# A change to a kernel

A Trainium2 kernel in raw Bass. Each change is traced through the code before it is run; then its result is given, and at the end why.

## The inputs

From the reference program:

~~~python
kernel_name = 'mk_dlrm_tower_d1_rec_r8_418a2e'
~~~

The reference program's inputs, by name, type and shape:

~~~text
dense_ctx: float32 [2048, 16]
ids: int32 [2048, 32]
tbl_0: float32 [1000, 16]
tbl_1: float32 [125000, 16]
tbl_2: float32 [12500, 16]
tbl_3: float32 [1000, 16]
tbl_4: float32 [1000, 16]
tbl_5: float32 [1250, 16]
tbl_6: float32 [125000, 16]
tbl_7: float32 [125000, 16]
tbl_8: float32 [12500, 16]
tbl_9: float32 [1000, 16]
tbl_10: float32 [125000, 16]
tbl_11: float32 [12500, 16]
tbl_12: float32 [1250, 16]
tbl_13: float32 [12500, 16]
tbl_14: float32 [1250, 16]
tbl_15: float32 [125000, 16]
tbl_16: float32 [1250, 16]
tbl_17: float32 [12500, 16]
tbl_18: float32 [1000, 16]
tbl_19: float32 [1250, 16]
tbl_20: float32 [1000, 16]
tbl_21: float32 [1000, 16]
tbl_22: float32 [12500, 16]
tbl_23: float32 [125000, 16]
tbl_24: float32 [12500, 16]
tbl_25: float32 [12500, 16]
tbl_26: float32 [125000, 16]
tbl_27: float32 [1000, 16]
tbl_28: float32 [12500, 16]
tbl_29: float32 [1250, 16]
tbl_30: float32 [1000, 16]
tbl_31: float32 [1250, 16]
W_top1: float32 [208, 512]
b_top1: float32 [512]
W_top2: float32 [512, 256]
b_top2: float32 [256]
W_top3: float32 [256, 1]
L0_rec_W0: float32 [32, 32, 64]
L0_rec_W1: float32 [32, 64, 64]
L0_rec_W2: float32 [32, 64, 64]
~~~

## The kernel

This version passes the check below.

~~~python
from contextlib import ExitStack
import concourse.bass as bass
from concourse import mybir
import numpy as np
ALU = mybir.AluOpType
ACT = mybir.ActivationFunctionType
AX_X = mybir.AxisListType.X
F32 = mybir.dt.float32
I32 = mybir.dt.int32
P = 128
FIELDS = 32
DIM = 16
K = 64
BATCH = 2048
Q = P // FIELDS
SB = 64
STEPS = BATCH // SB
COLS = SB * DIM
BLK = COLS // 2
XI = COLS // Q // DIM
TILES = BATCH // P
C0 = 5
CP = C0 - 1
CL = FIELDS * K // P
NT = CL // 2
NA = CP
POOL_CHUNK = NT - 1
CD = CL - 1
RING = 10
SP_QUADS, ACT_QUADS = (0, 1), (2, 3)
ALL_QUADS = 0, 2, 1, 3
H1, H2 = 512, 256
DENSE = 16
TOP = K + DENSE
GROUPS_L1 = [(0, 3), (3, 2), (5, 2), (8, 3), (11, 3), (14, 2)]
GROUPS_L2 = [(0, 2), (2, 3), (5, 2), (8, 3), (11, 1), (12, 2), (14, 2)]
GROUPS_LAST = [(0, 2), (2, 3), (5, 2), (8, 3), (11, 1), (12, 2), (14, 1), (15, 1)]
A_USED = CD - (NT - NA)
POOL_AFTER_L1, POOL_AFTER_L2 = 9, 11
POOL_AFTER_L1_OF_0, POOL_AFTER_L2_OF_0 = 1, 14
L0_AFTER = 3
L0_OF_1_AFTER = 10, 13
L0_OF_2_AFTER = 7
DVE_L0_OF_2_BEFORE = 2
GATHERED_BEFORE, THEN = 44, 4
LAST_GROUP = TILES // 2
MLP_AFTER = 5
BUSY_BETWEEN, BUSY_BEHIND = 2, 4
BUSY_AT_END = 2, 1
LAST_PAIR_AFTER = {1: 0, 9: 1}, {4: 2, 12: 3}
def mlp_part_of_turn(s):
    group, part = divmod(s - 4, 4)
    return (group, part) if s >= 4 and (group, part) != (0, 3) else None
def mlp_before(group):
    return 3 + 4 * (group - 1) if group > 0 else 0
def mlp_until(s):
    group, part = divmod(max(0, s - 4), 4)
    return 0 if s < 4 else 3 if (group, part) == (0, 3) else mlp_before(group) + part + 1
def tiles_of(group):
    return slice(max(0, 2 * group - 1), min(2 * group + 1, TILES))
def z_cols(t):
    return slice((t + 1) % 2 * P, ((t + 1) % 2 + 1) * P)
def gathers_before(s):
    return min(GATHERED_BEFORE + XI * s, XI * STEPS)
def sums_by_act(s):
    return s >= 4
def stored(s):
    return 32 * (s + 2)
def l0_by_dve(s):
    return min(2 * CP * (s + 1), 5 * CP)
def l0_by_pool(s):
    return CP * (s - 1) - CP // 2
def of_block(x, b):
    return x.rearrange("p (h b n) -> p b h n", h=2, b=2)[:, b]
def halves(acc):
    return acc.rearrange("p (h n) -> p h n", h=2)
def dve_slot(c):
    return c if c < POOL_CHUNK else c - 1
def dve_from(s, layer):
    if layer == 1:
        return max(0, 2 * CD * s - CD)
    return min(2 * CD * (s + 1), 2 * CD * STEPS - CD)
def pool_from(s, layer):
    if layer == 1:
        return max(0, 2 * s - 1)
    return min(2 * s + 2, 2 * STEPS - 1)
def build_kernel(nc, ids, table, first_row, dense_t, w0_mh, w0_hm, w1, w2, w_top1, b_top1, w_top2,
                 b_top2, w_top3, scratch, y):
    with ExitStack() as ctx:
        def sb(name, shape, dt=F32):
            return ctx.enter_context(nc.sbuf_tensor(name, shape, dt))
        def psum(name, shape, dt=F32):
            return ctx.enter_context(nc.psum_tensor(name, shape, dt))
        def sem(name):
            return ctx.enter_context(nc.semaphore(name))
        ids_s = sb("ids_s", [P, STEPS * XI], I32)
        first_s = sb("first_s", [P, 1], I32)
        x_rows = sb("x_rows", [P, 2, XI * DIM])
        spread = sb("spread", [P, 3, NT, COLS])
        q_tile = sb("q_tile", [P, COLS])
        p_dve = sb("p_dve", [P, RING, COLS])
        p_pool = sb("p_pool", [P, COLS])
        x_s = sb("x_s", [P, 2, COLS])
        p_l0 = sb("p_l0", [P, C0, COLS])
        out_l = sb("out_l", [P, 3, BLK])
        z = sb("z", [P, 2, 3, 2, SB // 2])
        z_all = sb("z_all", [P, 2, 2 * P])
        h1 = sb("h1", [P, H1 // P, 2 * P])
        h2 = h1[:, 0:H2 // P, :]
        y_row = h1[0:1, H2 // P, :]
        w0_b = sb("w0_b", [P, CP, K])
        w0_s = sb("w0_s", [P, C0, K])
        w1_s = sb("w1_s", [P, CL, K])
        w2_s = sb("w2_s", [P, CL, K])
        wt1 = sb("wt1", [P, 2, H1])
        wt2 = sb("wt2", [P, H1 // P, H2])
        small = sb("small", [P, (H1 + 2 * H2) // P])
        bt1, bt2, wt3 = small[:, 0:H1 // P], small[:, H1 // P:(H1 + H2) // P], small[:, (H1 + H2) // P:]
        acc0 = psum("acc0", [P, BLK])
        acc1 = [psum(f"acc1_{u}", [P, BLK]) for u in range(2)]
        acc2 = psum("acc2", [P, BLK])
        xa = psum("xa", [P, COLS])
        xb = psum("xb", [P, COLS])
        ids_loaded = sem("ids_loaded")
        ids_rest_loaded = sem("ids_rest_loaded")
        w_loaded = sem("w_loaded")
        ids_ready = sem("ids_ready")
        w0_ready = sem("w0_ready")
        gathered = [sem(f"gathered{u}") for u in range(2)]
        x_stored = sem("x_stored")
        half_stored_by_act = sem("half_stored_by_act")
        q_loaded = sem("q_loaded")
        half_gathered = [[sem(f"half{b}_of_step{s}_gathered") for b in range(2)] for s in range(2)]
        half_q_loaded = [[sem(f"half{b}_of_step{s}_q_loaded") for b in range(2)] for s in range(2)]
        half_a_loaded = [[sem(f"half{b}_of_step{s}_a_loaded") for b in range(2)] for s in range(2)]
        a_loaded = [sem(f"a_loaded{u}") for u in range(3)]
        b_loaded = [sem(f"b_loaded{u}") for u in range(3)]
        l0_made = sem("l0_made")
        l0_made_by_dve = sem("l0_made_by_dve")
        squares_made = sem("squares_made")
        l0_used = sem("l0_used")
        dve_made = sem("dve_made")
        dve_used = sem("dve_used")
        pool_made = sem("pool_made")
        pool_used = sem("pool_used")
        x1s_ready = sem("x1s_ready")
        x2s_ready = sem("x2s_ready")
        x1a_ready = sem("x1a_ready")
        x1b_ready = sem("x1b_ready")
        x2a_ready = sem("x2a_ready")
        x2b_ready = sem("x2b_ready")
        out_ready = [sem(f"out{n}_ready") for n in range(3)]
        z_made = [sem(f"z{n}_made") for n in range(3)]
        z_moved = sem("z_moved")
        dense_loaded = sem("dense_loaded")
        mlp_made = sem("mlp_made")
        mlp_done = sem("mlp_done")
        y_stored = sem("y_stored")
        CONSTS = [
            (w0_s[:], w0_mh.rearrange("(c p) k -> p c k", p=P)),
            (w0_b[:], w0_hm.rearrange("(c p) k -> p c k", p=P)),
            (w1_s[:], w1.rearrange("(c p) k -> p c k", p=P)),
            (w2_s[:], w2.rearrange("(c p) k -> p c k", p=P)),
            (wt2[:], w_top2.rearrange("(c p) n -> p c n", p=P)),
            (wt3, w_top3), (bt1, b_top1), (bt2, b_top2),
            (wt1[:, 0, :], w_top1[0:P]), (wt1[0:TOP, 1, :], w_top1[P:]),
        ]
        LOADED = 16 * len(CONSTS)
        FIRST_IDS = 2 * XI
        block = ctx.enter_context(nc.Block())
        def store_half_by(engine, s, b, signal):
            engine.wait_ge(half_gathered[s][b], 16 * XI // 2)
            n = XI // 2 * DIM
            for first in 0, FIELDS:
                dst = scratch[s, first:first + FIELDS, b * BLK:(b + 1) * BLK].rearrange(
                    "m (j n) -> m j n", j=Q)
                engine.dma_start(dst, x_rows[:, s, b * n:(b + 1) * n]).then_inc(signal, 16)
        def load_tiles_by(engine, s, first_tile, n, quads, signal):
            for q in quads:
                o = Q * first_tile + q + 1
                first = scratch[s, o:o + 1, :]
                src = bass.AP(first.tensor, first.offset, [[COLS, FIELDS], [Q * COLS, n], [1, COLS]])
                engine.dma_start(spread[q * FIELDS:(q + 1) * FIELDS, s % 3, first_tile:first_tile + n, :],
                                 src).then_inc(signal, 16)
        def load_half_by(engine, s, b, quads):
            cols = slice(b * BLK, (b + 1) * BLK)
            for q in quads:
                engine.dma_start(q_tile[q * FIELDS:(q + 1) * FIELDS, cols],
                                 scratch[s, 0:FIELDS, cols]).then_inc(half_q_loaded[s][b], 16)
            for i, n, signal in ((0, NA, half_a_loaded[s][0]),) if b == 0 else \
                    ((0, NA // 2, half_a_loaded[s][1]), (NA // 2, NA - NA // 2, a_loaded[s])):
                for q in quads:
                    o = Q * i + q + 1
                    first = scratch[s, o:o + 1, cols]
                    src = bass.AP(first.tensor, first.offset, [[COLS, FIELDS], [Q * COLS, n], [1, BLK]])
                    engine.dma_start(spread[q * FIELDS:(q + 1) * FIELDS, s, i:i + n, cols],
                                     src).then_inc(signal, 16)
        @block.sync
        def _(sp):
            def store_x(s):
                sp.wait_ge(gathered[s % 2], 16 * XI * (s // 2))
                for first in 0, FIELDS:
                    dst = scratch[s, first:first + FIELDS, :].rearrange("m (j n) -> (m j) n", j=Q)
                    sp.dma_start(dst, x_rows[:, s % 2, :]).then_inc(x_stored, 16)
            def load_half(s, b, quads):
                load_half_by(sp, s, b, quads)
            def load_a(s):
                if s >= 3:
                    sp.wait_ge(dve_made, dve_from(s - 3, 2) + A_USED)
                sp.wait_ge(x_stored, stored(s))
                load_tiles_by(sp, s, 0, NA, ALL_QUADS, a_loaded[s % 3])
            def load_b(s, quads):
                if s >= 3:
                    sp.wait_ge(dve_made, dve_from(s - 3, 2) + CD)
                    sp.wait_ge(pool_made, pool_from(s - 3, 2) + 1)
                load_tiles_by(sp, s, NA, NT - NA, quads, b_loaded[s % 3])
            def q_is_free(s):
                if s >= 1:
                    sp.wait_ge(l0_made_by_dve, l0_by_dve(s - 1))
                    sp.wait_ge(squares_made, 2 * s)
                if s >= 3:
                    sp.wait_ge(l0_made, l0_by_pool(s - 1))
            def load_q(s):
                q_is_free(s)
                for q in ALL_QUADS:
                    sp.dma_start(q_tile[q * FIELDS:(q + 1) * FIELDS, :],
                                 scratch[s, 0:FIELDS, :]).then_inc(q_loaded, 16)
            sp.dma_start(ids_s[:, 0:FIRST_IDS], ids[:, 0:FIRST_IDS]).then_inc(ids_loaded, 16)
            sp.dma_start(first_s[:], first_row).then_inc(ids_loaded, 16)
            sp.dma_start(ids_s[:, FIRST_IDS:], ids[:, FIRST_IDS:]).then_inc(ids_rest_loaded, 16)
            for dst, src in CONSTS:
                sp.dma_start(dst, src).then_inc(w_loaded, 16)
            for b in range(2):
                store_half_by(sp, 0, b, x_stored)
                sp.wait_ge(x_stored, 32 * (b + 1))
                load_half(0, b, SP_QUADS)
            load_b(0, SP_QUADS)
            store_half_by(sp, 1, 0, x_stored)
            sp.wait_ge(x_stored, 96)
            q_is_free(1)
            load_half(1, 0, ALL_QUADS)
            sp.wait_ge(half_stored_by_act, 32)
            load_half(1, 1, SP_QUADS)
            load_b(1, SP_QUADS)
            store_x(2)
            sp.wait_ge(x_stored, stored(2))
            load_q(2)
            load_a(2)
            for s in range(2, STEPS):
                load_b(s, ALL_QUADS)
                if s + 1 < STEPS:
                    store_x(s + 1)
                    load_a(s + 1)
                    load_q(s + 1)
        @block.gpsimd
        def _(pool):
            def gather(n):
                s, i = divmod(n, XI)
                if n == 0:
                    pool.wait_ge(ids_ready, 1)
                if n == FIRST_IDS:
                    pool.wait_ge(ids_ready, 2)
                if i == 0 and s >= 2:
                    pool.wait_ge(x_stored, stored(s - 2))
                if i == 0 and s == 3:
                    pool.wait_ge(half_stored_by_act, 32)
                nc.gpsimd.indirect_dma_start(
                    out=x_rows[:, s % 2, i * DIM:(i + 1) * DIM], out_offset=None, in_=table,
                    in_offset=bass.IndirectOffsetOnAxis(ap=ids_s[:, n:n + 1], axis=0),
                ).then_inc(half_gathered[s][i * 2 // XI] if s < 2 else gathered[s % 2], 16)
            def first_layer_products(s):
                pool.wait_ge(q_loaded, 16 * Q * (s - 1))
                pool.wait_ge(a_loaded[s % 3], 16 * Q * (s // 3 + 1))
                pool.wait_ge(l0_used, 2 * s)
                if s == 2:
                    pool.wait_ge(l0_made_by_dve, l0_by_dve(2))
                q = q_tile[:].rearrange("p (o n) -> p o n", o=1).broadcast_to([P, 2, COLS])
                for c in (0, 2) if s > 2 else (2,):
                    nc.gpsimd.tensor_tensor(p_l0[:, c:c + 2, :], spread[:, s % 3, c:c + 2, :],
                                            q, ALU.mult).then_inc(l0_made, 2)
            def product(s, layer):
                n = pool_from(s, layer)
                pool.wait_ge(x1s_ready if layer == 1 else x2s_ready, s + 1)
                if layer == 1:
                    pool.wait_ge(b_loaded[s % 3], 16 * Q * (s // 3 + 1))
                if n > 0:
                    pool.wait_ge(pool_used, n)
                nc.gpsimd.tensor_tensor(p_pool[:], spread[:, s % 3, POOL_CHUNK, :], x_s[:, layer - 1, :],
                                        ALU.mult).then_inc(pool_made, 1)
            def gathers(first, end):
                for n in range(min(first, XI * STEPS), min(end, XI * STEPS)):
                    gather(n)
            gathers(0, 3 * XI)
            product(0, 1)
            gathers(3 * XI, 3 * XI + THEN)
            product(1, 1)
            gathers(3 * XI + THEN, gathers_before(1) + THEN)
            for s in range(1, STEPS):
                n = gathers_before(s)
                if s + 1 < STEPS:
                    first_layer_products(s + 1)
                if s > 1:
                    gathers(n, n + THEN)
                product(s - 1, 2)
                gathers(n + THEN, n + 2 * THEN if s > 1 else n + 3 * THEN)
                if s + 1 < STEPS:
                    product(s + 1, 1)
                gathers(n + 2 * THEN if s > 1 else n + 3 * THEN, n + XI)
            product(STEPS - 1, 2)
        @block.scalar
        def _(act):
            def relu_a(acc, signal):
                for b in range(2):
                    for to in 0, K:
                        last = nc.scalar.activation(of_block(xa[to:to + K, :], b),
                                                    halves(acc[b * K:(b + 1) * K, :]), ACT.Relu)
                last.then_inc(signal, 1)
            def relu_b(acc, signal):
                for b in range(2):
                    lo, hi = acc[b * K:b * K + FIELDS, :], acc[b * K + FIELDS:(b + 1) * K, :]
                    for q in range(Q):
                        last = nc.scalar.activation(of_block(xb[q * FIELDS:(q + 1) * FIELDS, :], b),
                                                    halves(hi if q % 2 == 0 else lo), ACT.Relu)
                last.then_inc(signal, 1)
            def relu_s(acc, layer, signal):
                for b in range(2):
                    for to in 0, K:
                        last = nc.scalar.activation(of_block(x_s[to:to + K, layer - 1, :], b),
                                                    halves(acc[b * K:(b + 1) * K, :]), ACT.Relu)
                last.then_inc(signal, 1)
            def squares(s):
                act.wait_ge(q_loaded, 16 * Q * (s - 1))
                act.wait_ge(l0_used, 2 * s)
                nc.scalar.activation(p_l0[:, CP, :], q_tile[:], ACT.Square).then_inc(squares_made, 2)
            def half_squares(s, b):
                act.wait_ge(half_q_loaded[s][b], 16 * Q)
                if s > 0:
                    act.wait_ge(l0_used, 2 * s)
                cols = slice(b * BLK, (b + 1) * BLK)
                nc.scalar.activation(p_l0[:, CP, cols], q_tile[:, cols], ACT.Square).then_inc(squares_made, 1)
            def x1_a(s):
                if s == 1:
                    act.wait_ge(dve_made, POOL_CHUNK)
                if s >= 2:
                    act.wait_ge(dve_made, dve_from(s - 2, 2) + POOL_CHUNK)
                act.wait_ge(l0_used, 2 * (s + 1))
                relu_a(acc0, x1a_ready)
            def x1_s(s):
                if s > 0:
                    act.wait_ge(pool_made, pool_from(s - 1, 1) + 1)
                relu_s(acc0, 1, x1s_ready)
            def out_0(s):
                if s > 0:
                    act.wait_ge(z_made[0], s)
                nc.scalar.activation(out_l[:, 0, :], acc0[:], ACT.Relu).then_inc(out_ready[0], 1)
            def sums_0(s, part):
                act.wait_ge(out_ready[0], s + 1)
                if part == 0 and s % 2 == 0:
                    act.wait_ge(z_moved, s // 2 - 1)
                for i in range(part * SB // 4, (part + 1) * SB // 4):
                    cols = out_l[:, 0, i * DIM:(i + 1) * DIM]
                    last = nc.scalar.activation(cols, cols, ACT.Relu,
                                                accum_out=z[:, s // 2 % 2, 0, s % 2, i:i + 1])
                if part == 1:
                    last.then_inc(z_made[0], 1)
            def x1_b(s):
                if s == 1:
                    act.wait_ge(dve_made, CD)
                if s >= 2:
                    act.wait_ge(dve_made, dve_from(s - 2, 2) + CD)
                relu_b(acc0, x1b_ready)
            def x2_a(s):
                act.wait_ge(dve_used, dve_from(s, 1) + CD)
                if s == 0:
                    act.wait_ge(pool_used, 1)
                if s + 1 < STEPS:
                    act.wait_ge(dve_made, dve_from(s + 1, 1) + POOL_CHUNK)
                else:
                    act.wait_ge(dve_made, dve_from(s - 1, 2) + POOL_CHUNK)
                relu_a(acc1[s % 2], x2a_ready)
            def x2_b(s):
                if s + 1 < STEPS:
                    act.wait_ge(dve_made, dve_from(s + 1, 1) + CD)
                else:
                    act.wait_ge(dve_made, dve_from(s - 1, 2) + CD)
                relu_b(acc1[s % 2], x2b_ready)
            def x2_s(s):
                if s > 0:
                    act.wait_ge(pool_made, pool_from(s - 1, 2) + 1)
                relu_s(acc1[s % 2], 2, x2s_ready)
            def out_1(s):
                if s > 0:
                    act.wait_ge(z_made[1], s)
                nc.scalar.activation(out_l[:, 1, :], acc1[s % 2][:], ACT.Relu).then_inc(out_ready[1], 1)
            def out_2(s):
                act.wait_ge(dve_used, dve_from(s, 2) + CD)
                if s > 0:
                    act.wait_ge(z_made[2], s)
                nc.scalar.activation(out_l[:, 2, :], acc2[:], ACT.Relu).then_inc(out_ready[2], 1)
            def move_sums(t, to, k, n):
                to_cols = z_all[to:to + K, k, z_cols(t)].rearrange("p (u h b i) -> p b u h i",
                                                                  u=2, h=2, b=2)
                for b in range(2):
                    last = nc.scalar.activation(
                        to_cols[:, b], z[b * K:(b + 1) * K, t % 2, n].rearrange("p u (h i) -> p u h i", h=2),
                        ACT.Copy)
                return last
            def move_z01(t):
                act.wait_ge(z_made[0], 2 * (t + 1))
                move_sums(t, 0, 0, 0)
                act.wait_ge(z_made[1], 2 * (t + 1))
                move_sums(t, K, 0, 1)
            def move_z2(t):
                act.wait_ge(z_made[2], 2 * (t + 1))
                move_sums(t, 0, 1, 2).then_inc(z_moved, 1)
            def load_dense(group):
                tiles = tiles_of(group)
                first, last = z_cols(tiles.start), z_cols(tiles.stop - 1)
                act.dma_start(z_all[K:TOP, 1, first.start:last.stop],
                              dense_t[:, tiles.start * P:tiles.stop * P]).then_inc(dense_loaded, 16)
            def evict(group, part, h, chunks, bias, n_cols):
                act.wait_ge(mlp_made, mlp_before(group) + part + 1)
                for i, n in enumerate(chunks):
                    last = nc.scalar.activation(h[:, n, 0:n_cols], acc0[:, i * n_cols:(i + 1) * n_cols], ACT.Relu,
                                                bias=bias[:, n:n + 1])
                last.then_inc(mlp_done, 1)
            def store_y(group, part, n_cols):
                n = mlp_before(group) + part + 1
                act.wait_ge(mlp_made, n)
                nc.scalar.activation(y_row[:, 0:n_cols], acc0[0:1, 0:n_cols], ACT.Copy).then_inc(mlp_done, 1)
                act.wait_ge(mlp_done, n)
                tiles = tiles_of(group)
                act.dma_start(y[:, tiles.start * P:tiles.stop * P], y_row[:, 0:n_cols]).then_inc(y_stored, 16)
            def mlp_pair(group, part):
                if part == 0:
                    evict(group, 0, h1, (0, 1), bt1, 2 * P)
                elif part == 1:
                    act.wait_ge(y_stored, 16 * group)
                    evict(group, 1, h1, (2, 3), bt1, 2 * P)
                    load_dense(group + 1)
                elif part == 2:
                    evict(group, 2, h2, (0, 1), bt2, 2 * P)
                else:
                    store_y(group, 3, 2 * P)
            def mlp_single(group, part):
                if part == 0:
                    if group > 0:
                        act.wait_ge(y_stored, 16 * group)
                    evict(group, 0, h1, range(H1 // P), bt1, P)
                    if group < LAST_GROUP:
                        load_dense(group + 1)
                elif part == 1:
                    evict(group, 1, h2, range(H2 // P), bt2, P)
                else:
                    store_y(group, 2, P)
            load_dense(0)
            for b in range(2):
                act.wait_ge(x_stored, 32 * (b + 1))
                load_half_by(act, 0, b, ACT_QUADS)
                if b == 1:
                    load_tiles_by(act, 0, NA, NT - NA, ACT_QUADS, b_loaded[0])
                half_squares(0, b)
            act.wait_ge(w_loaded, LOADED)
            x1_a(0)
            x1_s(0)
            out_0(0)
            for s in range(STEPS):
                x1_b(s)
                if s >= 2:
                    out_2(s - 2)
                if s >= 1:
                    x2_a(s - 1)
                if sums_by_act(s):
                    sums_0(s, 0)
                if s == 0:
                    store_half_by(act, 1, 1, half_stored_by_act)
                    half_squares(1, 0)
                    act.wait_ge(half_stored_by_act, 32)
                    load_half_by(act, 1, 1, ACT_QUADS)
                    load_tiles_by(act, 1, NA, NT - NA, ACT_QUADS, b_loaded[1])
                    half_squares(1, 1)
                if s > 1 and s + 1 < STEPS:
                    squares(s + 1)
                if mlp_part_of_turn(s):
                    group, part = mlp_part_of_turn(s)
                    (mlp_pair if group > 0 else mlp_single)(group, part)
                if s == STEPS - 1:
                    move_z01(TILES - 2)
                    move_z2(TILES - 2)
                if s >= 1:
                    x2_b(s - 1)
                if s == STEPS - 1:
                    mlp_pair(LAST_GROUP - 1, 0)
                if s == 1:
                    squares(2)
                if s >= 1:
                    x2_s(s - 1)
                    out_1(s - 1)
                if sums_by_act(s) and s + 1 < STEPS:
                    sums_0(s, 1)
                if s % 2 == 1 and 3 <= s < STEPS - 1:
                    move_z01(s // 2 - 1)
                    move_z2(s // 2 - 1)
                if s + 1 < STEPS:
                    x1_a(s + 1)
                    x1_s(s + 1)
                    out_0(s + 1)
            x2_a(STEPS - 1)
            mlp_pair(LAST_GROUP - 1, 1)
            out_2(STEPS - 2)
            x2_b(STEPS - 1)
            x2_s(STEPS - 1)
            mlp_pair(LAST_GROUP - 1, 2)
            out_1(STEPS - 1)
            sums_0(STEPS - 1, 1)
            mlp_pair(LAST_GROUP - 1, 3)
            move_z01(TILES - 1)
            out_2(STEPS - 1)
            move_z2(TILES - 1)
            for part in range(3):
                mlp_single(LAST_GROUP, part)
            act.wait_ge(y_stored, 16 * (LAST_GROUP + 1))
        @block.vector
        def _(dve):
            def over(x, n):
                return x.rearrange("p (o n) -> p o n", o=1).broadcast_to([P, n, x.shape[1]])
            def products(s, layer, c, n):
                i = dve_from(s, layer) + dve_slot(c)
                if i + n > RING:
                    dve.wait_ge(dve_used, i + n - RING)
                to, tile = i % RING, c % NT
                x = xa if c < NT else xb
                nc.vector.tensor_tensor(p_dve[:, to:to + n, :], spread[:, s % 3, tile:tile + n, :],
                                        over(x[:], n), ALU.mult).then_inc(dve_made, n)
            def layer1(s, c, n):
                if c == 0:
                    dve.wait_ge(x1a_ready, s + 1)
                    dve.wait_ge(a_loaded[s % 3], 16 * Q * (s // 3 + 1))
                if c <= NA < c + n:
                    dve.wait_ge(b_loaded[s % 3], 16 * Q * (s // 3 + 1))
                if c == NT:
                    dve.wait_ge(x1b_ready, s + 1)
                products(s, 1, c, n)
            def layer2(s, c, n):
                if c == 0:
                    dve.wait_ge(x2a_ready, s + 1)
                if c == NT:
                    dve.wait_ge(x2b_ready, s + 1)
                products(s, 2, c, n)
            def sums(s, n):
                if s % 2 == 0 and s >= 4:
                    dve.wait_ge(z_moved, s // 2 - 1)
                dve.wait_ge(out_ready[n], s + 1)
                nc.vector.reduce_sum(z[:, s // 2 % 2, n, s % 2, :],
                                     out_l[:, n, :].rearrange("p (i d) -> p i d", d=DIM),
                                     AX_X).then_inc(z_made[n], 1)
            def first_layer_half(s, b, first, n):
                dve.wait_ge(half_q_loaded[s][b], 16 * Q)
                if b == 0:
                    dve.wait_ge(half_a_loaded[s][0], 16 * Q)
                elif first == 0:
                    dve.wait_ge(half_a_loaded[s][1], 16 * Q)
                else:
                    dve.wait_ge(a_loaded[s], 16 * Q)
                if s > 0:
                    dve.wait_ge(l0_used, 2 * s)
                cols = slice(b * BLK, (b + 1) * BLK)
                nc.vector.tensor_tensor(p_l0[:, first:first + n, cols], spread[:, s, first:first + n, cols],
                                        over(q_tile[:, cols], n), ALU.mult).then_inc(l0_made_by_dve, n)
            def first_layer_of_2():
                dve.wait_ge(q_loaded, 16 * Q)
                dve.wait_ge(a_loaded[2], 16 * Q)
                dve.wait_ge(l0_used, 4)
                n = CP // 2
                nc.vector.tensor_tensor(p_l0[:, 0:n, :], spread[:, 2, 0:n, :],
                                        over(q_tile[:], n), ALU.mult).then_inc(l0_made_by_dve, 2 * n)
            dve.wait_ge(ids_loaded, 32)
            nc.vector.tensor_tensor(ids_s[:, 0:FIRST_IDS], ids_s[:, 0:FIRST_IDS],
                                    first_s[:].broadcast_to([P, FIRST_IDS]), ALU.add).then_inc(ids_ready, 1)
            dve.wait_ge(ids_rest_loaded, 16)
            nc.vector.tensor_tensor(ids_s[:, FIRST_IDS:], ids_s[:, FIRST_IDS:],
                                    first_s[:].broadcast_to([P, STEPS * XI - FIRST_IDS]),
                                    ALU.add).then_inc(ids_ready, 1)
            dve.wait_ge(w_loaded, LOADED)
            for part in (w0_s[:, 0:CP - 1, :], w0_b[:, 0:CP - 1, :]), \
                    (w0_s[0:K, CP - 1, :], w0_b[0:K, CP - 1, :]), \
                    (w0_s[K:P - FIELDS, CP - 1, :], w0_b[K:P - FIELDS, CP - 1, :]):
                nc.vector.tensor_tensor(part[0], part[0], part[1], ALU.add).then_inc(w0_ready, 1)
            first_layer_half(0, 0, 0, CP)
            first_layer_half(0, 1, 0, CP // 2)
            first_layer_half(0, 1, CP // 2, CP // 2)
            for s in range(STEPS):
                for c, n in GROUPS_L1:
                    if c == NT:
                        if not sums_by_act(s):
                            sums(s, 0)
                        if s >= 2:
                            sums(s - 2, 1)
                    if s == 0 and c == L0_OF_1_AFTER[0] + 1:
                        first_layer_half(1, 0, 0, CP)
                    if s == 0 and c == L0_OF_1_AFTER[1] + 1:
                        first_layer_half(1, 1, 0, CP // 2)
                        first_layer_half(1, 1, CP // 2, CP // 2)
                    layer1(s, c, n)
                if s >= 2:
                    sums(s - 2, 2)
                if s >= 1:
                    for c, n in GROUPS_L2:
                        if s == 1 and c == DVE_L0_OF_2_BEFORE:
                            first_layer_of_2()
                        layer2(s - 1, c, n)
            for c, n in GROUPS_LAST:
                if c == NT:
                    sums(STEPS - 2, 1)
                    sums(STEPS - 2, 2)
                if c == CL - 2:
                    sums(STEPS - 1, 1)
                layer2(STEPS - 1, c, n)
            sums(STEPS - 1, 2)
        @block.tensor
        def _(pe):
            def contract(acc, w, prod, start, stop):
                for b in range(2):
                    last = nc.tensor.matmul(halves(acc[b * K:(b + 1) * K, :]), w, of_block(prod, b),
                                            start=start, stop=stop)
                return last
            def layer0(s, evictions):
                if evictions > 0:
                    pe.wait_ge(mlp_done, evictions)
                pe.wait_ge(x1b_ready, s)
                pe.wait_ge(out_ready[0], s)
                for c in CP, *range(CP):
                    if c == CP:
                        pe.wait_ge(squares_made, 2 * (s + 1))
                    elif s == 2 and c < CP // 2:
                        pe.wait_ge(l0_made_by_dve, l0_by_dve(2))
                    else:
                        pe.wait_ge(l0_made, l0_by_pool(s) - CP + c + 1)
                    last = contract(acc0, w0_s[:, c, :], p_l0[:, c, :], c == CP, c == CP - 1)
                last.then_inc(l0_used, 2)
            def layer0_half(s, h):
                if s > 0 and h == 0:
                    pe.wait_ge(x1b_ready, s)
                    pe.wait_ge(out_ready[0], s)
                for c in CP, *range(CP):
                    if c == CP:
                        pe.wait_ge(squares_made, 2 * s + h + 1)
                    else:
                        pe.wait_ge(l0_made_by_dve, 2 * CP * s + CP * h + c + 1)
                    for b in range(2):
                        last = nc.tensor.matmul(halves(acc0[b * K:(b + 1) * K, :])[:, h], w0_s[:, c, :],
                                                of_block(p_l0[:, c, :], b)[:, h],
                                                start=c == CP, stop=c == CP - 1)
                last.then_inc(l0_used, 1)
            def keep_busy(acc, n):
                for _ in range(n):
                    nc.tensor.matmul(acc[0:K, :], w1_s[:, 0, :],
                                     wt2[:, 0:BLK // H2, :].rearrange("p k n -> p (k n)"), start=True, stop=True)
            def pool_chunk(s, stop):
                pe.wait_ge(pool_made, pool_from(s, 1) + 1)
                contract(acc1[s % 2], w1_s[:, POOL_CHUNK, :], p_pool[:], False, stop
                         ).then_inc(pool_used, 1)
            def layer1(s, c):
                if c == 0 and s >= 2:
                    pe.wait_ge(out_ready[1], s - 1)
                if c != POOL_CHUNK:
                    i = dve_from(s, 1) + dve_slot(c)
                    pe.wait_ge(dve_made, i + 1)
                    contract(acc1[s % 2], w1_s[:, c, :], p_dve[:, i % RING, :], c == 0,
                             c == CL - 1 and s > 0).then_inc(dve_used, 1)
                if s == 1 and c == POOL_AFTER_L1_OF_0:
                    pool_chunk(0, True)
                if s > 0 and c == POOL_AFTER_L1:
                    pool_chunk(s, False)
            def layer2(s, c):
                if c == 0 and s > 0:
                    pe.wait_ge(out_ready[2], s)
                if c != POOL_CHUNK:
                    i = dve_from(s, 2) + dve_slot(c)
                    pe.wait_ge(dve_made, i + 1)
                    contract(acc2, w2_s[:, c, :], p_dve[:, i % RING, :], c == 0, c == CL - 1
                             ).then_inc(dve_used, 1)
                if c == (POOL_AFTER_L2 if s > 0 else POOL_AFTER_L2_OF_0):
                    pe.wait_ge(pool_made, pool_from(s, 2) + 1)
                    contract(acc2, w2_s[:, POOL_CHUNK, :], p_pool[:], False, False
                             ).then_inc(pool_used, 1)
            def acc0_is_free(step, evictions):
                pe.wait_ge(x1b_ready, step + 1)
                pe.wait_ge(out_ready[0], step + 1)
                if evictions > 0:
                    pe.wait_ge(mlp_done, evictions)
            def blocks(out, terms):
                for i, (w, x) in enumerate(terms):
                    for b in range(2):
                        last = nc.tensor.matmul(out[b * K:(b + 1) * K, :], w[:, b * K:(b + 1) * K], x,
                                                start=i == 0, stop=i == len(terms) - 1)
                return last
            def last_layer(n_cols):
                for k in range(H2 // P):
                    last = nc.tensor.matmul(acc0[0:1, 0:n_cols], wt3[:, k:k + 1], h2[:, k, 0:n_cols],
                                            start=(k == 0), stop=(k == H2 // P - 1))
                return last
            def z_is_there(group):
                pe.wait_ge(z_moved, tiles_of(group).stop)
                pe.wait_ge(dense_loaded, 16 * (group + 1))
            def mlp_pair(step, group, part):
                if part < 2:
                    z_is_there(group)
                acc0_is_free(step, mlp_before(group) + part)
                for n in range(2):
                    out = acc0[:, n * 2 * P:(n + 1) * 2 * P]
                    if part < 2:
                        cols = slice((2 * part + n) * P, (2 * part + n + 1) * P)
                        last = blocks(out, ((wt1[:, 0, cols], z_all[:, 0, :]),
                                            (wt1[0:TOP, 1, cols], z_all[0:TOP, 1, :])))
                    elif part == 2:
                        last = blocks(out, [(wt2[:, k, n * P:(n + 1) * P], h1[:, k, :])
                                            for k in range(H1 // P)])
                if part == 3:
                    last = last_layer(2 * P)
                last.then_inc(mlp_made, 1)
            def mlp_single(step, group, part):
                t = tiles_of(group).start
                if part == 0:
                    z_is_there(group)
                acc0_is_free(step, mlp_before(group) + part)
                if part == 0:
                    for n in range(H1 // P):
                        cols = slice(n * P, (n + 1) * P)
                        nc.tensor.matmul(acc0[:, cols], wt1[:, 0, cols], z_all[:, 0, z_cols(t)],
                                         start=True, stop=False)
                        last = nc.tensor.matmul(acc0[:, cols], wt1[0:TOP, 1, cols], z_all[0:TOP, 1, z_cols(t)],
                                                start=False, stop=True)
                elif part == 1:
                    for n in range(H2 // P):
                        cols = slice(n * P, (n + 1) * P)
                        for k in range(H1 // P):
                            last = nc.tensor.matmul(acc0[:, cols], wt2[:, k, cols], h1[:, k, 0:P],
                                                    start=(k == 0), stop=(k == H1 // P - 1))
                else:
                    last = last_layer(P)
                last.then_inc(mlp_made, 1)
            pe.wait_ge(w_loaded, LOADED)
            pe.wait_ge(w0_ready, 3)
            layer0_half(0, 0)
            keep_busy(acc2, BUSY_BETWEEN)
            layer0_half(0, 1)
            keep_busy(acc2, BUSY_BEHIND)
            for s in range(STEPS):
                for c in range(CL):
                    layer1(s, c)
                    if c == MLP_AFTER and mlp_part_of_turn(s):
                        group, part = mlp_part_of_turn(s)
                        (mlp_pair if group > 0 else mlp_single)(s, group, part)
                    if s == 0 and c in L0_OF_1_AFTER:
                        layer0_half(1, L0_OF_1_AFTER.index(c))
                if s > 0:
                    for c in range(CL):
                        layer2(s - 1, c)
                        if c == (L0_AFTER if s > 1 else L0_OF_2_AFTER) and s + 1 < STEPS:
                            layer0(s + 1, mlp_until(s))
                        if s + 1 == STEPS and c in LAST_PAIR_AFTER[0]:
                            mlp_pair(s, LAST_GROUP - 1, LAST_PAIR_AFTER[0][c])
            for c in range(CL):
                layer2(STEPS - 1, c)
                if c in LAST_PAIR_AFTER[1]:
                    mlp_pair(STEPS - 1, LAST_GROUP - 1, LAST_PAIR_AFTER[1][c])
            pe.wait_ge(out_ready[1], STEPS)
            keep_busy(acc1[0], BUSY_AT_END[0])
            mlp_single(STEPS - 1, LAST_GROUP, 0)
            keep_busy(acc1[0], BUSY_AT_END[1])
            mlp_single(STEPS - 1, LAST_GROUP, 1)
            mlp_single(STEPS - 1, LAST_GROUP, 2)
def pairs():
    delta, m = np.divmod(np.arange(CP * P), FIELDS)
    m = np.concatenate([m, np.arange(FIELDS)])
    return m, (m + np.concatenate([delta + 1, np.zeros(FIELDS, int)])) % FIELDS
def layer_rows():
    c, p = np.divmod(np.arange(CL * P), P)
    m = (p % FIELDS + Q * (c % NT) + p // FIELDS + 1) % FIELDS
    h = (p + FIELDS * (c // NT)) % K
    return m * K + h
def kernel(**inputs):
    import concourse.bacc as bacc
    from concourse.bass_utils import run_bass_kernel_spmd
    raw = {k: np.asarray(v) for k, v in inputs.items()}
    m, h = pairs()
    w0 = raw["L0_rec_W0"]
    w0_mh = np.zeros((C0 * P, K), np.float32)
    w0_mh[:len(m)] = w0[m, h]
    tables = [raw[f"tbl_{f}"] for f in range(FIELDS)]
    starts = np.cumsum([0] + [len(t) for t in tables[:-1]]).astype(np.int32)
    ids = raw["ids"].reshape(STEPS, Q, XI, FIELDS).transpose(3, 1, 0, 2).reshape(P, STEPS, XI)
    ids_of_halves = raw["ids"][:2 * SB].reshape(2, 2, Q, XI // 2, FIELDS).transpose(4, 2, 0, 1, 3)
    arrays = dict(
        ids=np.concatenate([ids_of_halves.reshape(P, 2, XI), ids[:, 2:]], axis=1).reshape(P, STEPS * XI),
        table=np.concatenate(tables), first_row=np.repeat(starts, Q)[:, None],
        dense_t=raw["dense_ctx"].T, w0_mh=w0_mh, w0_hm=w0[h, m][:CP * P],
        w1=raw["L0_rec_W1"].reshape(FIELDS * K, K)[layer_rows()],
        w2=raw["L0_rec_W2"].reshape(FIELDS * K, K)[layer_rows()],
        w_top1=raw["W_top1"], b_top1=raw["b_top1"].reshape(H1 // P, P).T,
        w_top2=raw["W_top2"], b_top2=raw["b_top2"].reshape(H2 // P, P).T,
        w_top3=raw["W_top3"].reshape(H2 // P, P).T,
    )
    arrays = {f"in_{k}": np.ascontiguousarray(v) for k, v in arrays.items()}
    nc = bacc.Bacc("TRN2", target_bir_lowering=False, num_devices=1)
    aps = {k[3:]: nc.dram_tensor(k, v.shape, mybir.dt.from_np(v.dtype), kind="ExternalInput").ap()
           for k, v in arrays.items()}
    y = nc.dram_tensor("y", (1, BATCH), F32, kind="ExternalOutput").ap()
    scratch = nc.dram_tensor("x0_of_steps", (STEPS, 2 * FIELDS, COLS), F32, kind="Internal").ap()
    build_kernel(nc, scratch=scratch, y=y, **aps)
    result = run_bass_kernel_spmd(nc, [arrays], core_ids=[0])
    return result.results[0]["y"].reshape(BATCH, 1)
~~~

## The check

Each version is built for the chip and then run in the instruction-level simulator with its race detector on. The run must end, and the outputs must be finite and agree with the reference within bounds. A version can fail by a data race, a semaphore race, a deadlock, NaN or inf, wrong values, a read of memory that it has not written, or a refusal by the build. The simulator fills memory that was never written with NaN and refuses most reads of bytes that still belong to an earlier tile.

## Change 1, to the kernel above

~~~diff
--- before.py
+++ after.py
@@ -64,6 +64,14 @@
     return min(GATHERED_BEFORE + XI * s, XI * STEPS)
 def sums_by_act(s):
     return s >= 4
+def copied(s, layer):
+    return s > 1 or layer == 2 and s > 0
+def sums_1_by_act(s):
+    return 2 <= s < STEPS - 2
+def sums_1_until(s):
+    return min(max(0, s - 1), STEPS - 4)
+def sums_1_by_dve(s):
+    return s + 1 - sums_1_until(s)
 def stored(s):
     return 32 * (s + 2)
 def l0_by_dve(s):
@@ -151,6 +159,7 @@
         x2b_ready = sem("x2b_ready")
         out_ready = [sem(f"out{n}_ready") for n in range(3)]
         z_made = [sem(f"z{n}_made") for n in range(3)]
+        z1_made_by_act = sem("z1_made_by_act")
         z_moved = sem("z_moved")
         dense_loaded = sem("dense_loaded")
         mlp_made = sem("mlp_made")
@@ -328,6 +337,14 @@
                         last = nc.scalar.activation(of_block(x_s[to:to + K, layer - 1, :], b),
                                                     halves(acc[b * K:(b + 1) * K, :]), ACT.Relu)
                 last.then_inc(signal, 1)
+            def copy_a(layer):
+                return nc.scalar.activation(xa[:], x_s[:, layer - 1, :], ACT.Copy)
+            def copy_b(layer):
+                for q in range(Q):
+                    of = (q + 1) % Q * FIELDS
+                    last = nc.scalar.activation(xb[q * FIELDS:(q + 1) * FIELDS, :],
+                                                x_s[of:of + FIELDS, layer - 1, :], ACT.Copy)
+                return last
             def squares(s):
                 act.wait_ge(q_loaded, 16 * Q * (s - 1))
                 act.wait_ge(l0_used, 2 * s)
@@ -343,9 +360,14 @@
                     act.wait_ge(dve_made, POOL_CHUNK)
                 if s >= 2:
                     act.wait_ge(dve_made, dve_from(s - 2, 2) + POOL_CHUNK)
+                if copied(s, 1):
+                    act.wait_ge(x1s_ready, s + 1)
+                    copy_a(1).then_inc(x1a_ready, 1)
+                else:
+                    act.wait_ge(l0_used, 2 * (s + 1))
+                    relu_a(acc0, x1a_ready)
+            def x1_s(s):
                 act.wait_ge(l0_used, 2 * (s + 1))
-                relu_a(acc0, x1a_ready)
-            def x1_s(s):
                 if s > 0:
                     act.wait_ge(pool_made, pool_from(s - 1, 1) + 1)
                 relu_s(acc0, 1, x1s_ready)
@@ -363,34 +385,59 @@
                                                 accum_out=z[:, s // 2 % 2, 0, s % 2, i:i + 1])
                 if part == 1:
                     last.then_inc(z_made[0], 1)
+            def sums_1(s):
+                act.wait_ge(out_ready[1], s + 1)
+                if s % 2 == 0 and s >= 4:
+                    act.wait_ge(z_moved, s // 2 - 1)
+                for i in range(SB // 2):
+                    cols = out_l[:, 1, i * DIM:(i + 1) * DIM]
+                    last = nc.scalar.activation(cols, cols, ACT.Relu,
+                                                accum_out=z[:, s // 2 % 2, 1, s % 2, i:i + 1])
+                last.then_inc(z1_made_by_act, 1)
             def x1_b(s):
                 if s == 1:
                     act.wait_ge(dve_made, CD)
                 if s >= 2:
                     act.wait_ge(dve_made, dve_from(s - 2, 2) + CD)
-                relu_b(acc0, x1b_ready)
-            def x2_a(s):
+                if copied(s, 1):
+                    copy_b(1).then_inc(x1b_ready, 1)
+                else:
+                    relu_b(acc0, x1b_ready)
+            def layer1_is_done(s):
                 act.wait_ge(dve_used, dve_from(s, 1) + CD)
                 if s == 0:
                     act.wait_ge(pool_used, 1)
+            def x2_a(s):
+                if not copied(s, 2):
+                    layer1_is_done(s)
                 if s + 1 < STEPS:
                     act.wait_ge(dve_made, dve_from(s + 1, 1) + POOL_CHUNK)
                 else:
                     act.wait_ge(dve_made, dve_from(s - 1, 2) + POOL_CHUNK)
-                relu_a(acc1[s % 2], x2a_ready)
+                if copied(s, 2):
+                    act.wait_ge(x2s_ready, s + 1)
+                    copy_a(2).then_inc(x2a_ready, 1)
+                else:
+                    relu_a(acc1[s % 2], x2a_ready)
             def x2_b(s):
                 if s + 1 < STEPS:
                     act.wait_ge(dve_made, dve_from(s + 1, 1) + CD)
                 else:
                     act.wait_ge(dve_made, dve_from(s - 1, 2) + CD)
-                relu_b(acc1[s % 2], x2b_ready)
+                if copied(s, 2):
+                    copy_b(2).then_inc(x2b_ready, 1)
+                else:
+                    relu_b(acc1[s % 2], x2b_ready)
             def x2_s(s):
+                layer1_is_done(s)
                 if s > 0:
                     act.wait_ge(pool_made, pool_from(s - 1, 2) + 1)
                 relu_s(acc1[s % 2], 2, x2s_ready)
             def out_1(s):
                 if s > 0:
-                    act.wait_ge(z_made[1], s)
+                    act.wait_ge(z_made[1], sums_1_by_dve(s - 1))
+                if sums_1_until(s - 1) > 0:
+                    act.wait_ge(z1_made_by_act, sums_1_until(s - 1))
                 nc.scalar.activation(out_l[:, 1, :], acc1[s % 2][:], ACT.Relu).then_inc(out_ready[1], 1)
             def out_2(s):
                 act.wait_ge(dve_used, dve_from(s, 2) + CD)
@@ -408,7 +455,9 @@
             def move_z01(t):
                 act.wait_ge(z_made[0], 2 * (t + 1))
                 move_sums(t, 0, 0, 0)
-                act.wait_ge(z_made[1], 2 * (t + 1))
+                act.wait_ge(z_made[1], sums_1_by_dve(2 * t + 1))
+                if t > 0:
+                    act.wait_ge(z1_made_by_act, sums_1_until(2 * t + 1))
                 move_sums(t, K, 0, 1)
             def move_z2(t):
                 act.wait_ge(z_made[2], 2 * (t + 1))
@@ -466,6 +515,10 @@
             out_0(0)
             for s in range(STEPS):
                 x1_b(s)
+                if s >= 1 and copied(s - 1, 2):
+                    x2_s(s - 1)
+                if sums_1_by_act(s - 2):
+                    sums_1(s - 2)
                 if s >= 2:
                     out_2(s - 2)
                 if s >= 1:
@@ -494,22 +547,27 @@
                 if s == 1:
                     squares(2)
                 if s >= 1:
-                    x2_s(s - 1)
+                    if not copied(s - 1, 2):
+                        x2_s(s - 1)
                     out_1(s - 1)
                 if sums_by_act(s) and s + 1 < STEPS:
                     sums_0(s, 1)
                 if s % 2 == 1 and 3 <= s < STEPS - 1:
                     move_z01(s // 2 - 1)
                     move_z2(s // 2 - 1)
-                if s + 1 < STEPS:
+                if s + 1 < STEPS and copied(s + 1, 1):
+                    x1_s(s + 1)
+                    out_0(s + 1)
+                    x1_a(s + 1)
+                elif s + 1 < STEPS:
                     x1_a(s + 1)
                     x1_s(s + 1)
                     out_0(s + 1)
+            x2_s(STEPS - 1)
             x2_a(STEPS - 1)
             mlp_pair(LAST_GROUP - 1, 1)
             out_2(STEPS - 2)
             x2_b(STEPS - 1)
-            x2_s(STEPS - 1)
             mlp_pair(LAST_GROUP - 1, 2)
             out_1(STEPS - 1)
             sums_0(STEPS - 1, 1)
@@ -594,7 +652,7 @@
                     if c == NT:
                         if not sums_by_act(s):
                             sums(s, 0)
-                        if s >= 2:
+                        if s >= 2 and not sums_1_by_act(s - 2):
                             sums(s - 2, 1)
                     if s == 0 and c == L0_OF_1_AFTER[0] + 1:
                         first_layer_half(1, 0, 0, CP)
@@ -624,11 +682,15 @@
                     last = nc.tensor.matmul(halves(acc[b * K:(b + 1) * K, :]), w, of_block(prod, b),
                                             start=start, stop=stop)
                 return last
+            def x1_is_read(s):
+                pe.wait_ge(x1s_ready, s + 1)
+                pe.wait_ge(out_ready[0], s + 1)
+                if not copied(s, 1):
+                    pe.wait_ge(x1b_ready, s + 1)
             def layer0(s, evictions):
                 if evictions > 0:
                     pe.wait_ge(mlp_done, evictions)
-                pe.wait_ge(x1b_ready, s)
-                pe.wait_ge(out_ready[0], s)
+                x1_is_read(s - 1)
                 for c in CP, *range(CP):
                     if c == CP:
                         pe.wait_ge(squares_made, 2 * (s + 1))
@@ -685,8 +747,7 @@
                     contract(acc2, w2_s[:, POOL_CHUNK, :], p_pool[:], False, False
                              ).then_inc(pool_used, 1)
             def acc0_is_free(step, evictions):
-                pe.wait_ge(x1b_ready, step + 1)
-                pe.wait_ge(out_ready[0], step + 1)
+                x1_is_read(step)
                 if evictions > 0:
                     pe.wait_ge(mlp_done, evictions)
             def blocks(out, terms):
~~~

### Trace

1. The hunks, in order.
- Helpers: `copied(s,1)` holds for s≥2, `copied(s,2)` for s≥1. `sums_1_by_act` holds for 2≤s<30, with `sums_1_until` and `sums_1_by_dve` as counts.
- New semaphore `z1_made_by_act`.
- `copy_a` and `copy_b`: ScalarE copies from `x_s` (SBUF) to `xa` and `xb` (PSUM, two banks each).
- `x1_a` copies after `x1s_ready`; the `l0_used` wait is added to `x1_s`.
- `sums_1` on ScalarE: in place on `out_l[:,1]`, accumulator output into `z`.
- `x1_b`, `x2_a` and `x2_b` copy; `layer1_is_done` goes into `x2_s`.
- `out_1` and `move_z01` wait on the split counts.
- ScalarE order: `x2_s(s-1)` moves early, and `x1_s` and `out_0` come before `x1_a`. In the tail `x2_s(31)` comes first.
- VectorE skips `sums(s-2,1)` for steps 2..29.
- TensorE: `x1_is_read` replaces the `x1b_ready` waits in `layer0` and `acc0_is_free`.

2. Values and operands. `relu_s` and `relu_a` write the same layout: partition p holds k = p mod 64. So `copy_a` gives what `relu_a` gave. In `relu_b`, quadrants 0 and 2 hold `hi` (k 32..63) and quadrants 1 and 3 hold `lo`. In `copy_b`, `of` is 32, 64, 96, 0 for q = 0..3, which in `x_s` is hi, lo, hi, lo. The two match. The outputs are fp32. The Trainium skill, ScalarE: Activation LUTs, gives a PSUM free size of up to 4K, and 1024 is inside it. Every start partition is a multiple of 32.

3. Does a copy read `x_s` before it is written? `x1_a(s)` waits `x1s_ready ≥ s+1`, and `x1_s(s)` precedes it in the copied branch. `x1_b(s)` comes after that wait on the same queue. `x2_a(s)` waits `x2s_ready ≥ s+1`. In turn 2, `x2_s(1)` raises the count to 2, since `x2_s(0)` ran late in turn 1, and `x2_a(1)` needs 2. In the tail, `x2_s(31)` gives 32 and `x2_a(31)` needs 32. Read after write is closed.

4. Does `x1_s(s+1)` overwrite `x_s[:,0]` while `copy_b(1)` of step s still reads it? Both are on ScalarE, and program order is not taken as completion. In turn 2, `x2_b(1)` waits `dve_made ≥ dve_from(2,1)+15 = 60`. Those products include c=8, behind `dve.wait_ge(x1b_ready, 3)`, so `x1_b(2)` is complete before `x1_s(3)`. In general `x2_b(s-1)` closes it. GpSimd's read is closed by `pool_made ≥ pool_from(s,1)+1`.

5. Layer 2, same question: `x2_s(s-1)` in turn s against `copy_b(2)` of step s-2. `x1_b(s)` precedes it and waits `dve_from(s-2,2)+15`, which is 75 for s=3. Those products sit behind `x2b_ready ≥ s-1`. In the tail, `x2_s(31)` waits `dve_used ≥ 930`. TensorE issues `layer2(30)` only after that count, so this wait does not cover it. But `x2_s(31)` also waits `pool_made ≥ 63`, which is `product(30,2)`, and that waits only `x2s_ready ≥ 31` and `pool_used ≥ 62`.

6. Following step 5. The reader in question is `x2_b(30)`, in turn 31, and the writer is `x2_s(31)`. The counts are `dve_from(31,1) = 915`, `dve_from(29,2) = 900` and `dve_from(30,2) = 930`. Between reader and writer on ScalarE stand `mlp_pair(7,0)` and `out_1(30)`; `x2_s(30)` has moved away from there.
- `evict(7,0)` waits `mlp_made ≥ 28`. TensorE issues that part after `layer2(30)` c=1, which needs `dve_made ≥ 932`, behind `x2a_ready ≥ 31` only. `x2b_ready ≥ 31` is first waited at c=8.
- `z_is_there(7)` needs `z_moved ≥ 15`, from `move_z2(14)`, which comes before `x2_b(30)`.
- `out_1(30)` waits `z_made[1] ≥ 2` and `z1_made_by_act ≥ 28`, both from earlier instructions.
- `pool_used ≥ 62` is `pool_chunk(31)`, inside `layer1(31)`.

No semaphore orders `x2_b(30)`'s read of `x_s[:,1]` before `x2_s(31)`'s write. The pair is a write after a read on one engine. The Trainium skill, PSUM — Partial Sum Buffer, states that the ScalarE queue is strict FIFO. It does not state completion order. Three activations lie between the two: two evictions and `out_1(30)`. With starts in order, a later write overtaking a read issued four instructions earlier is improbable, but no wait closes it. The suspicion stays open.

7. acc0 with the `x1b_ready` wait removed. For copied steps the readers of the layer 0 result in `acc0` are `x1_s` and `out_0`, and both are waited. For step 1, `layer0(2)` waits `x1b_ready ≥ 2`, which covers `x1_a(1)` through VectorE only if completion is in order. `out_ready[0] ≥ 2` comes from a later instruction on the same queue, as it did before the change. `out_0(s+1)` follows the `l0_used` wait now in `x1_s`.

8. acc1. `layer1(s)` c=0 waits `out_ready[1] ≥ s-1`. `out_1(s-2)` follows `x2_a(s-2)`, which waited `x2s_ready ≥ s-1`, so `x2_s` had finished reading. `x2_s` waits for all 15 chunks; `pool_chunk(s)` at c=9 lies before the last of them.

9. Counts of the layer 1 sums. VectorE does steps 0, 1, 30 and 31, so `z_made[1]` ends at 4. ScalarE does steps 2..29, which is 28.
- `sums_1_until`: s=1→0, 2→1, 29→28, 31→28.
- `sums_1_by_dve`: 0→1, 1→2, 2→2, 29→2, 30→3, 31→4.
- `out_1(3)` waits (2, 1); `sums_1(2)` ran earlier in turn 4.
- `out_1(31)` waits (3, 28).
- `move_z01(1)` in turn 5 needs 2, and `sums_1(3)` runs in that turn.
- `move_z01(14)` in turn 31 needs 28, and `sums_1(29)` precedes it.
- `move_z01(15)` needs 4.

The slot in `z`: `sums_1(4)` waits `z_moved ≥ 1`, while `move_z2(0)` ran in turn 3. The tail `sums(30,1)` waits 14. All counts are reachable.

10. Deadlock? In turn s, `x2_s(s-1)` needs `layer1(s-1)` on TensorE, which depends on earlier turns only. It also needs GpSimd's `product(s-2,2)`. That follows `first_layer_products(s)`, and `x1_s(s)` already depended on those.
- `x1_s(s+1)` needs `layer0(s+1)`, issued after `layer2(s-1)` c=3. That needs `x2_a(s-1)` (earlier in the turn), `squares(s+1)`, the eviction and `first_layer_products(s+1)`.
- The last of these follows `product(s,1)`, which needs `pool_used` from `layer2(s-2)`, already issued.
- In turn 1, `squares(2)` precedes `x1_s(2)`.
- In the tail, `pool_made ≥ 63` needs nothing later on ScalarE.
- `out_2(s-2)` follows `x2_s(s-1)` with its wait already implied.

No cycle appears.

11. xa and xb. The `dve_made` waits that free them are kept in every branch. VectorE reads only behind the ready semaphores, whose counts per step are unchanged, so no two engines are in these banks at once.

12. Weighing. Values, counts and waits hold on every trip traced. The one open point is step 6: `x2_s(31)` writing `x_s[:,1]` after `x2_b(30)` read it, closed only by the in-order ScalarE queue with three instructions between. In turns 3 to 31, `act.wait_ge(dve_made, dve_from(s - 2, 2) + CD)` closes the same pair; the tail has no such line. If the detector asks for a semaphore on a same-engine write after read, the run reports a data race there. The printed code guards its other ScalarE overwrites with explicit waits, such as `z1_made_by_act` in `out_1`, which suggests that such pairs count. The forecast is a data race in the tail, with a pass close behind.

Verdict before the run: it fails with a data race (chance of passing: 45 in 100).

### Result

The version failed with a data race.

~~~text
RaceCondition: Single-core race (core 0)
WRITE(x_s) without proper synchronization with prior op READ(x_s) which is Activation instruction #2663, but this WRITE is only synchronized with Activation instructions through #2662.
Prior Instruction I-6112 : ACT Activation wait:S[dve_made]>=930 out=[dt.float32@xb_set:[[1024, 32], [1, 1024]]] in=[dt.float32@x_s_set+66560:[[2048, 32], [1, 1024]], 0, 1, 0] func=ActivationFunctionType.Copy 
Current Instruction I-6124 : ACT Activation wait:S[pool_made]>=63 out=[dt.float32@x_s_set+1024:[[2048, 64], [512, 2], [1, 256]]] in=[dt.float32@acc1_1_set:[[512, 64], [1, 512]], 0, 1, 0] func=ActivationFunctionType.Relu 
~~~

## Trying a fix

Step 6 found this fault. Prior I-6112 is `x2_b(30)`: `dve_made>=930`, and its input offset 66560 = 32·2048 + 1024 is layer 2 of `x_s`. Current I-6124, `pool_made>=63`, is `x2_s(31)`. A repair must supply a wait for `x2b_ready` 31; `x2_s` serves every step.

~~~diff
--- before.py
+++ after.py
@@ -431,4 +431,6 @@
             def x2_s(s):
                 layer1_is_done(s)
+                if copied(s - 1, 2):
+                    act.wait_ge(x2b_ready, s)
                 if s > 0:
                     act.wait_ge(pool_made, pool_from(s - 1, 2) + 1)
~~~

`x2_b(s - 1)` raises `x2b_ready` to s with its last copy, so the wait orders all four reads, and `x2_a` before them, ahead of the write. For s = 31 the count is 31. `x2_b(s - 1)` comes earlier on the same queue, so its increment does not depend on the wait and no cycle arises. In the loop the reader ran one turn earlier. The remaining risk is a race hidden behind the first report, most likely in the tail or around `sums_1`; the counts traced there hold. Chance of passing: 85 in 100.

The patched version passed the check.

The run confirms that one wait closes the race and that no second fault stood behind it; the patched version was not run on a chip. The patch cures the fault and gives up nothing of the change: inside the loop `x1_b` already implies the wait. "A repair must supply a wait for `x2b_ready` 31" is too strong, since `dve_made` ≥ 945, reached only after that increment, would order the pair too.

## Why change 1 failed

The rule comes from the message: an activation's write must be synchronized with an earlier activation's read of the same bytes, even on one engine. Before the change `x2_b` read `acc1`, and only GpSimd read `x_s`, closed by `pool_made`; the tail needed no more.

Harm on a chip is unsettled (not run). The Trainium skill, PSUM — Partial Sum Buffer, calls the ScalarE queue strict FIFO.

The trace in hindsight. Step 6 decided it: its counts 915, 930, 932 and 28 hold, and so does the 63 of step 5. The result settles the doubt of step 12: the detector does demand a semaphore for a write after a read on ScalarE, with activations in between. Step 10 is false in "with its wait already implied". `out_2(s-2)` waits `dve_used ≥ 30s − 15`, while `x2_s(s-1)` waits only 30s − 30 (75 against 60 for s = 3). The wait is still met by `layer2(s-2)`, so no deadlock follows. Step 8 is false for s = 2: `x2_a(0)` is not a copied step and waits no `x2s_ready`. There `layer2(0)` closes the read, since its wait `pool_made ≥ 3` is `product(0,2)`, behind `x2s_ready ≥ 1`. Its last clause is false for s = 0: `pool_chunk(0)` is issued in `layer1(1)` after c=1, and `pool_used ≥ 1` in `layer1_is_done(0)` covers it. Step 7 is false in "only if completion is in order": `layer1(1)` on TensorE, before `layer0(2)`, waits for products made behind `x1a_ready ≥ 2`, which closes the read of `x1_a(1)`. The patched version passed, so none of these slips hid a fault.

To carry over. When a change makes an engine read a buffer that the same engine later overwrites, find the semaphore wait that orders each read before the next write. Check the hand-written tail after the loop separately, since it can lack the wait that closes the pair inside the loop.
